# A change to a kernel

A Trainium2 kernel in Tile for eight cores. Each change is traced through the code before it is run; then its result is given, and at the end why.

## The inputs

From the reference program:

~~~python
kernel_name = 'mk_macaron_d1_jaxref_r8_658e68'
_drawn_inputs = setup_float32
def setup_float32(seed: int=0):
    np.random.seed(seed)
    _w = jnp.asarray
    def _L0_attn_setup():
        import jax, jax.numpy as jnp
        import numpy as np
        D_MODEL = 128
        N_HEADS = 16
        HEAD_DIM = D_MODEL // N_HEADS
        SCALE = HEAD_DIM ** (-0.5)
        def apply_rotary(x):
            seq_len = x.shape[-2]
            freqs = 10000.0 ** (jnp.arange(0, HEAD_DIM, 2.0, dtype=jnp.float32) / HEAD_DIM)
            t = jnp.arange(seq_len, dtype=jnp.float32)
            angles = t[:, None] * freqs[None, :]
            sin = jnp.sin(angles)[None, None]
            cos = jnp.cos(angles)[None, None]
            x1, x2 = (x[..., ::2], x[..., 1::2])
            return jnp.concatenate([x1 * cos - x2 * sin, x2 * cos + x1 * sin], axis=-1)
        key = jax.random.key(0)
        ks = jax.random.split(key, 5)
        B, T = (2, 256)
        std = D_MODEL ** (-0.5)
        return {'x': jax.random.normal(ks[0], (B, T, D_MODEL), dtype=jnp.float32), 'qkv_w': jax.random.normal(ks[1], (D_MODEL, 3 * D_MODEL), dtype=jnp.float32) * std, 'qkv_b': jnp.zeros((3 * D_MODEL,), dtype=jnp.float32), 'out_w': jax.random.normal(ks[2], (D_MODEL, D_MODEL), dtype=jnp.float32) * std, 'out_b': jnp.zeros((D_MODEL,), dtype=jnp.float32)}
    _L0_attn_in = _L0_attn_setup()
    def _L0_ffn_setup():
        import jax, jax.numpy as jnp
        import numpy as np
        B, T, C = (4, 256, 128)
        E, F, K = (8, 256, 2)
        key = jax.random.key(0)
        k0, k1, k2, k3 = jax.random.split(key, 4)
        s = lambda d: 1.0 / np.sqrt(d)
        x = jax.random.normal(k0, (B, T, C), dtype=jnp.float32)
        Wr = jax.random.normal(k1, (E, C), dtype=jnp.float32) * s(C)
        W1 = jax.random.normal(k2, (E, 2 * F, C), dtype=jnp.float32) * s(C)
        W2 = jax.random.normal(k3, (E, C, F), dtype=jnp.float32) * s(F)
        return {'x': x, 'Wr': Wr, 'W1': W1, 'W2': W2}
    _L0_ffn_in = _L0_ffn_setup()
    _d = {'L0_attn_x': _L0_attn_in['x'], 'L0_attn_qkv_w': _L0_attn_in['qkv_w'], 'L0_attn_qkv_b': _L0_attn_in['qkv_b'], 'L0_attn_out_w': _L0_attn_in['out_w'], 'L0_attn_out_b': _L0_attn_in['out_b'], 'L0_ffn_Wr': _L0_ffn_in['Wr'], 'L0_ffn_W1': _L0_ffn_in['W1'], 'L0_ffn_W2': _L0_ffn_in['W2']}
    _x0 = _d['L0_attn_x']
    _d['L0_attn_x'] = jax.random.normal(jax.random.fold_in(jax.random.key(0), 1), (4, 1024, 128), dtype=_x0.dtype)
    del _x0
    return _d
def setup_float32(seed=0):
    import zlib
    import numpy as np
    out = dict(_drawn_inputs(seed))
    spreads = {'L0_attn_qkv_b': (0.0, 0.1), 'L0_attn_out_b': (0.0, 0.1)}
    factors = {}
    for name, (base, spread) in spreads.items():
        noise = np.random.default_rng([zlib.crc32(name.encode()), seed]).standard_normal(out[name].shape)
        drawn = base * np.exp(spread * noise) if base else spread * noise
        out[name] = jnp.asarray(drawn.astype(out[name].dtype))
    for name, factor in factors.items():
        out[name] = (out[name] * factor).astype(out[name].dtype)
    return out
def setup_inputs():
    return {k: jnp.asarray(v).astype(jnp.bfloat16) for k, v in setup_float32(0).items()}
~~~

## The kernel

This version passes the check below. Parts that the changes do not touch are left out, as marked.

~~~python
from contextlib import ExitStack
import numpy as np
import ml_dtypes
import concourse.bass as bass
import concourse.tile as tile
from concourse import mybir
from concourse.mybir import EngineType
from concourse.libnrt import (
    TRN2_NUM_CORES_PER_NODE,
    PhysicalAddress,
    get_dma_mask_from_physical,
    logical_to_physical_core_id,
)
from concourse.kernels.custom_comms.operand import DstId, remote_transfer
AF = mybir.ActivationFunctionType
ALU = mybir.AluOpType
BF = mybir.dt.bfloat16
F32 = mybir.dt.float32
I32 = mybir.dt.int32
NODE = TRN2_NUM_CORES_PER_NODE
GROUP = [list(range(8))]
SCALE = 8.0 ** -0.5
SAFE = 64.0
def input_shard_spec():
    return {"L0_attn_x": (("core_a", "core_b"), "hbm", None)}
def host_consts():
# ... lines 27 to 32 left out
    for half in range(2):
        tok = half * 512 + (4 * np.arange(128)[None, :] + np.arange(4)[:, None]).reshape(-1)
        for p in range(128):
            s, i = (p % 8) // 4, p % 4
            tab[half, p, 0] = cos[tok, i]
            tab[half, p, 1] = sin[tok, i] * (-1.0 if s == 0 else 1.0)
    ident = np.eye(128).astype(ml_dtypes.bfloat16)
    mask = np.zeros((128, 16), f32)
    for p in range(128):
        mask[p, p // 8] = 1.0
    return tab, ident, mask
def phys_of(arm, rank):
    first = arm.logical - arm.logical % 8
    return logical_to_physical_core_id(first + rank, arm.node_id_4, trn_type="TRN2")
def kernel(tc, ins, outs):
# ... lines 48 to 54 left out
    tab_d = nc.inline_tensor(tab_np, name="ropetab")
    ident_d = nc.inline_tensor(ident_np, name="ident")
    mask_d = nc.inline_tensor(mask_np, name="hmask")
    pid = nc.sync.partition_id()
# ... lines 59 to 63 left out
    QG = [(0, 0), (0, 1), (1, 0), (1, 1)]
    OG = [(0, 1), (1, 2), (3, 1)]
    with ExitStack() as st:
        cp = st.enter_context(tc.sbuf_pool(name="const", bufs=1))
        wp = st.enter_context(tc.sbuf_pool(name="work", bufs=2))
        cur = {}
        last_sil = []
        def psum_phase(a, b):
            if "st" in cur:
                cur["st"].close()
            cur["st"] = ExitStack()
            for tags in (a, b):
                pool = cur["st"].enter_context(tc.psum_pool(name="ps", bufs=1, reuse_waits="tile"))
                for tag, bufs in tags.items():
                    cur[tag] = (pool, bufs)
            cur["map"] = {}
            for tags in (a, b):
                for tag, bufs in tags.items():
                    if tag in "gc":
                        cur[tag][0].tile([128, 512], F32, name=tag, bufs=bufs)
        def slot(tag, shape, dt):
            tag = cur["map"].get(tag, tag)
            pool, bufs = cur[tag]
            return pool.tile(shape, dt, name=tag, bufs=bufs)
        def order(after, before):
            tc.add_manual_dep(
                after.ins, before.ins.name, mybir.DependencyInfo(mybir.DependencyClass.NoSync, mybir.DependencyReason.DATA)
            )
        def drain(gen):
            while True:
                try:
                    next(gen)
                except StopIteration as end:
                    return end.value
        yp = st.enter_context(tc.psum_pool(name="yp", bufs=1, reuse_waits="tile"))
        psum_phase({"g": 2, "c": 2}, {"v": 2})
        xb = cp.tile([128, 4, 128], BF, name="xb")
        nc.sync.dma_start(out=xb[:], in_=x[0].rearrange("(p t) c -> p t c", t=4))
        ident = cp.tile([128, 128], BF, name="ident")
        nc.scalar.dma_start(out=ident[:], in_=ident_d[:, :])
        wrn = cp.tile([8, 128], BF, name="wrn")
        nc.scalar.dma_start(out=wrn[:], in_=wr[:, :])
        w1T = [cp.tile([128, 2, 2, 2, 128], BF, name=f"w1T{k}") for k in range(4)]
        w2T = [cp.tile([128, 8, 128], BF, name=f"w2T{b}") for b in range(2)]
        w1f = w1.rearrange("e f c -> (e f) c")
        w2f = w2.rearrange("e c f -> (e c) f")
        def load_w1(k):
            nc.sync.dma_start_transpose(
                out=w1T[k][:].rearrange("p e v b f -> p (e v b f)"), in_=w1f[k * 1024 : (k + 1) * 1024, :]
            )
        def load_w2(b):
            nc.sync.dma_start_transpose(out=w2T[b][:].rearrange("p e c -> p (e c)"), in_=w2f[:, b * 128 : (b + 1) * 128])
# ... lines 116 to 121 left out
        Qm = [cp.tile([128, 16, 256], BF, name=f"Qm{g}") for g in range(2)]
        for g in range(2):
            nc.gpsimd.memset(Qm[g][:].bitcast(F32), 0.0)
        wqkv = cp.tile([128, 384], BF, name="wqkv")
        nc.gpsimd.dma_start(out=wqkv[:], in_=qkv_w[:, :])
        brow = cp.tile([1, 512], BF, name="brow")
        nc.gpsimd.dma_start(out=brow[:, 0:384], in_=qkv_b[None, :])
        nc.gpsimd.dma_start(out=brow[:, 384:512], in_=out_b[None, :])
        tab = cp.tile([128, 2, 512], F32, name="tab")
        nc.sync.dma_start(out=tab[:], in_=tab_d[bass.ds(pid % 2, 1), :, :, :].rearrange("o p a n -> p (o a) n"))
        bvc = cp.tile([128, 1], BF, name="bvc")
        nc.sync.dma_start(out=bvc[:], in_=qkv_b[256:384].rearrange("(p o) -> p o", o=1))
        hmask = cp.tile([128, 16], F32, name="hmask")
        nc.gpsimd.dma_start(out=hmask[:], in_=mask_d[:, :])
        wo = cp.tile([128, 128], BF, name="wo")
        nc.gpsimd.dma_start(out=wo[:], in_=out_w[:, :])
        def w1s(e, v, b):
            return w1T[e // 2][:, e % 2, v, b, :]
        def w2s(e, b):
            return w2T[b][:, e, :]
        epst = cp.tile([128, 1], F32, name="epst")
        nc.vector.memset(epst[:], 1e-5)
        mhalf = cp.tile([128, 4], F32, name="mhalf")
        nc.vector.memset(mhalf[:], -0.5)
        onec = cp.tile([128, 1], BF, name="onec")
        nc.vector.memset(onec[:], 1.0)
        ones = cp.tile([1, 128], BF, name="ones")
        nc.vector.memset(ones[:], 1.0)
        zeros = cp.tile([128, 512], BF, name="zeros")
        nc.vector.memset(zeros[:], 0.0)
        wrT = cp.tile([128, 8], BF, name="wrT")
        x1 = [cp.tile([128, 2, 128], F32, name=f"x1_{g}") for g in range(2)]
        x2 = [cp.tile([128, 1, 128], F32, name=f"x2_{q}") for q in range(4)]
        res = [cp.tile([128, nt, 128], BF, name=f"res{o}") for o, (_, nt) in enumerate(OG)]
        gath = [cp.tile([128, 8, nt * 128], BF, name=f"gath{o}") for o, (_, nt) in enumerate(OG)]
        KT = [[cp.tile([128, 256], BF, name=f"KT{s}{g}") for g in range(2)] for s in range(2)]
        VA = [[cp.tile([128, 2, 16, 9], BF, name=f"VA{s}{g}") for g in range(2)] for s in range(2)]
        o_n = [cp.tile([128, 1, 128], BF, name=f"o_n{q}") for q in range(4)]
        for g in range(2):
            nc.gpsimd.memset(VA[0][g][:], 1.0)
        identq = cp.tile([128, 2, 128], BF, name="identq")
        def warm(k, tag, after=None, n=256):
            w = yp.tile([128, n], F32, name=tag)
            for _ in range(k):
                mm = nc.tensor.matmul(w[:], lhsT=zeros[:, 0:128], rhs=zeros[:, 0:n], start=True, stop=True)
                if after is not None:
                    order(mm, after)
            return mm
        def act_table(func, after):
            d = wp.tile([1, 1], F32, name="dummy")
            cur["table"] = nc.scalar.activation(d[:], after, func)
            return cur["table"]
        def rsqrt(var, nt, how, table=AF.Silu, after=None):
            r = wp.tile([128, nt], F32, name="rs_r")
            if how == "act":
                cur["sqrt"] = sq = nc.scalar.activation(r[:], var, AF.Sqrt, bias=epst[:], scale=1.0)
                if after is not None:
                    order(sq, after)
                act_table(table, r[0:1, 0:1])
                r2 = wp.tile([128, nt], F32, name="rs_r2")
                nc.vector.reciprocal(out=r2[:], in_=r[:])
                return r2
            cur["pow"] = nc.gpsimd.tensor_tensor(out=r[:], in0=var, in1=mhalf[:, 0:nt], op=ALU.pow)
            return r
        stats_pow = []
        for i in range(6):
            st_ = cp.tile([128, 2, 9], F32, name=f"stats_pow{i}")
            nc.gpsimd.memset(st_[:, :, 6:8], 0.0)
            nc.gpsimd.memset(st_[:, :, 8:9], 128e-5)
            stats_pow.append(st_)
        def layernorm_T(*args, **kw):
            return drain(layernorm_gen(*args, **kw))
        def layernorm_gen(src, nt, name, how, table=AF.Silu, after=None, keep=None):
            eps_stats = how == "pow"
            stats = stats_pow.pop(0) if eps_stats else wp.tile([128, nt, 6], F32, name="stats")
            width = 9 if eps_stats else 6
            mv = wp.tile([128, nt, 2], F32, name="mv")
# ... lines 199 to 211 left out
            for g in range(nt // w):
                xn = wp.tile([128, w, 128], BF, name="xn")
                pt = slot("c", [128, w * 128], BF)
                for i in range(w):
                    t = w * g + i
# ... lines 217 to 219 left out
                    )
                    tr = nc.tensor.transpose(pt[:, i * 128 : (i + 1) * 128], xn[:, i, :], ident[:])
                    cur["firsttr" if i == 0 else "tr"] = tr
                    cur["tr3"] = tr
                    if "score" in cur:
                        order(tr, cur["score"])
                xnT = keep or wp.tile([128, w * 128], BF, name=f"xnT{name}", bufs=2)
                cur["xnT"] = nc.vector.tensor_copy(out=xnT[:], in_=pt[:])
                outs_.append(xnT)
            return outs_
        def router(xnTs, nt, dtype=BF):
            lg = slot("c", [128, nt, 8], F32)
            for t in range(nt):
                cur["lg"] = nc.tensor.matmul(
                    lg[:, t, :], lhsT=xnTs[t // 2][:, (t % 2) * 128 : (t % 2) * 128 + 128], rhs=wrT[:], start=True, stop=True
                )
            if "score" in cur:
                order(cur["lg"], cur["score"])
            top = wp.tile([128, nt, 8], F32, name="top")
            for t in range(nt):
                nc.vector.max(out=top[:, t, :], in_=lg[:, t, :])
            ssum = wp.tile([128, nt], F32, name="ssum")
            nc.vector.tensor_add(out=ssum[:], in0=top[:, :, 0], in1=top[:, :, 1])
            th = wp.tile([128, nt, 8], F32, name="th")
# ... lines 244 to 248 left out
            mask = wp.tile([128, nt, 8], F32, name="mask")
# ... lines 250 to 255 left out
            rw = wp.tile([128, nt, 8], dtype, name="rw" if dtype == BF else "rwf", bufs=3)
            cur["rw"] = nc.vector.scalar_tensor_tensor(out=rw[:], in0=th[:], scalar=1.0, in1=mask[:], op0=ALU.add, op1=ALU.mult)
            if dtype == F32:
                cur["rwf"] = cur["rw"]
                rb = wp.tile([128, nt, 8], BF, name="rwb16")
# ... lines 261 to 263 left out
        def start_y(nt, resid, ytag):
            n = nt * 128
            y = yp.tile([128, nt, 128], F32, name=ytag)
            if resid is not None:
                cur["ystart"] = nc.tensor.matmul(y[:], lhsT=ident[:], rhs=resid, start=True, stop=False, skip_group_check=True)
            else:
                cur["ystart"] = nc.tensor.matmul(
                    y[:].rearrange("p t c -> p (t c)"), lhsT=zeros[:, 0:128], rhs=zeros[:, 0:n], start=True, stop=False,
                    skip_group_check=True,
                )
            return y
        def scale_x(xnT, nt, rw, native, path, rtag, k, name="xs", after=None, keep=None):
            n = nt * 128
            epk = 512 // n
            xs = keep or wp.tile([128, epk, n], BF, name=f"{name}{k}")
            rwb = slot(rtag, [128, epk, n], F32)
            for i in range(epk):
                e = epk * k + i
                for t in range(nt):
                    mm = nc.tensor.matmul(
                        rwb[:, i, t * 128 : (t + 1) * 128], lhsT=rw(t, e).to_broadcast([128, 128]),
                        rhs=identq[:, 0 if native else 1, :], start=True, stop=True,
                    )
                    if after is not None:
                        order(mm, after)
            xb2 = xnT[:, None, :].to_broadcast([128, epk, n])
            if path == "dve":
                nc.vector.tensor_tensor(out=xs[:], in0=rwb[:], in1=xb2, op=ALU.mult)
            else:
                rws = wp.tile([128, epk, n], BF, name="rws", bufs=4)
# ... lines 294 to 299 left out
        def gate_group(xnT, nt, g, name, after=None, tag="g"):
            epg, n = 2 // nt, nt * 128
            gp = slot(tag, [128, epg, 2, n], F32)
            for i in range(epg):
                for b in range(2):
                    cur["gate"] = mm = nc.tensor.matmul(
                        gp[:, i, b, :], lhsT=w1s(epg * g + i, 1, b), rhs=xnT[:], start=True, stop=True
                    )
                    if after is not None:
                        order(mm, after)
            sil = wp.tile([128, epg, 2, n], BF, name=f"{name}{g}", bufs=1)
            last_sil.append(nc.scalar.activation(sil[:], gp[:], AF.Silu))
            return sil
        def val_group(xs, nt, g, sil, path, spare=None, after=None):
            epg, n = 2 // nt, nt * 128
            epk = 4 // nt
            vp = yp.tile([128, epg, 2, n], F32, name=spare) if spare == "y" else slot(spare or "v", [128, epg, 2, n], F32)
# ... lines 317 to 322 left out
            act = wp.tile([128, epg, 2, n], BF, name="actg", bufs=8)
            if path == "dve":
                cur["act"] = nc.vector.tensor_mul(out=act[:], in0=vp[:], in1=sil[:])
            else:
                vs = wp.tile([128, epg, 2, n], BF, name="vs", bufs=8)
# ... lines 328 to 330 left out
            return act
        def down_group(y, nt, g, act, last=False, after=None):
            epg = 2 // nt
            for i in range(epg):
                e = epg * g + i
                for b in range(2):
                    for t in range(nt):
                        cur["down"] = nc.tensor.matmul(
                            y[:, t, :], lhsT=act[:, i, b, t * 128 : (t + 1) * 128], rhs=w2s(e, b),
                            start=False, stop=(last and b == 1), skip_group_check=True,
                        )
                        if after is not None:
                            order(cur["down"], after)
        def ffn_units(xnT, nt, xs, y):
            n = nt * 128
            epk = 512 // n
            def hidden(e, bs):
                nb = len(bs)
                gv = slot("m", [128, 2, nb, n], F32)
                for i, b in enumerate(bs):
# ... lines 351 to 353 left out
                act = wp.tile([128, nb, n], BF, name="act", bufs=4)
                sil = wp.tile([128, nb, n], BF, name="sil", bufs=4)
                tg = wp.tile([128, nb, n], F32, name="tg", bufs=4)
# ... lines 357 to 360 left out
            def down(e, bs, act):
                for i, b in enumerate(bs):
                    for t in range(nt):
                        nc.tensor.matmul(
                            y[:, t, :], lhsT=act[:, i, t * 128 : (t + 1) * 128], rhs=w2s(e, b),
                            start=False, stop=(e == 7 and b == 1), skip_group_check=True,
                        )
            return hidden, down
        def ffn_bg(xnT, nt, rw, ytag, box):
            nk = 2 * nt
            xs = []
            for k in range(2):
                xs.append(scale_x(xnT, nt, rw, False, "dve", "m", k))
                yield
            y = start_y(nt, None, ytag)
            hidden, down = ffn_units(xnT, nt, xs, y)
            prev = []
            for u in range(16 // (3 - nt)):
                e, bs = (u // 2, [u % 2]) if nt == 2 else (u, [0, 1])
                prev.append((e, bs, hidden(e, bs)))
                if len(prev) > 2:
                    down(*prev.pop(0))
                yield
                if u in (1, 5) and len(xs) < nk:
                    xs.append(scale_x(xnT, nt, rw, False, "dve", "m", len(xs)))
                    yield
            for p in prev:
                down(*p)
            box.append(y)
            yield
        wab = cp.tile([128, 2, 2, 16, 2, 4], BF, name="wab")
        bab = cp.tile([128, 4], F32, name="bab")
        browp = cp.tile([1, 2, 2, 16, 2, 4], BF, name="browp")
        def prep_qkv():
            for j in range(2):
                src = wqkv[:, 128 * j : 128 * j + 128].rearrange("c (h i s) -> c h s i", i=4, s=2)
                nc.gpsimd.tensor_copy(out=wab[:, j, 0], in_=src)
                for s in range(2):
                    nc.gpsimd.tensor_copy(out=wab[:, j, 1, :, s, :], in_=src[:, :, 1 - s, :])
        def prep_brow(after):
            for j in range(2):
                src = brow[:, 128 * j : 128 * j + 128].rearrange("c (h i s) -> c h s i", i=4, s=2)
                order(nc.gpsimd.tensor_copy(out=browp[:, j, 0], in_=src), after)
                for s in range(2):
                    order(nc.gpsimd.tensor_copy(out=browp[:, j, 1, :, s, :], in_=src[:, :, 1 - s, :]), after)
        def prep_bias():
            pb = slot("c", [128, 4], F32)
            for j in range(4):
                mm = nc.tensor.matmul(
                    pb[:, j : j + 1], lhsT=browp[:, j // 2, j % 2].rearrange("c h s i -> c (h s i)"), rhs=ones[0:1, 0:1],
                    start=True, stop=True,
                )
                order(mm, pe["last"])
            return nc.vector.tensor_copy(out=bab[:], in_=pb[:])
        bb = cp.tile([128, 128], F32, name="bb")
        def prep_out_bias():
            pb = slot("c", [128, 128], F32)
            for k, (lhsT, rhs) in enumerate([(bvc[:].to_broadcast([128, 128]), wo[:]), (ones[:], brow[:, 384:512])]):
                mm = nc.tensor.matmul(pb[:], lhsT=lhsT, rhs=rhs, start=(k == 0), stop=(k == 1))
                order(mm, pe["last"])
            cur["bb"] = nc.scalar.copy(out=bb[:], in_=pb[:])
        def residual(grp, y):
            cur["x1"] = nc.vector.tensor_tensor(
                out=x1[grp][:], in0=y[:], in1=bb[:, None, :].to_broadcast([128, 2, 128]), op=ALU.add
            )
        qrs = [cp.tile([128, 256], BF, name=f"qr{g}") for g in range(2)]
        def mask_q(grp, heads):
            for h in heads:
                cur["masked"] = nc.vector.tensor_scalar(
                    out=Qm[grp][:, h, :], in0=qrs[grp][:], scalar1=hmask[:, h : h + 1], scalar2=None, op0=ALU.mult
                )
        def spread_q(grp, heads):
            for h in heads:
                nc.sync.dma_start(out=Qm[grp][8 * h : 8 * h + 8, h, :], in_=qrs[grp][8 * h : 8 * h + 8, :])
        def qkv(grp, y):
            (layer,) = yield from layernorm_gen(
                lambda t: y[:, t, :], 2, "2", "pow"
            )
            if grp == 0:
# ... lines 440 to 444 left out
            def values():
                vps = slot("c", [128, 2, 128], F32)
                for t in range(2):
                    cur["vmm"] = nc.tensor.matmul(
                        vps[:, t, :], lhsT=layer[:, t * 128 : (t + 1) * 128], rhs=wqkv[:, 256:384], start=True, stop=True
                    )
                copy = nc.scalar.copy if grp == 0 else nc.vector.tensor_copy
                cur["va"] = copy(out=VA[0][grp][:, :, :, 0:8], in_=vps[:].rearrange("p t (h d) -> p t h d", d=8))
            for j in (1, 0):
# ... lines 454 to 459 left out
                for k in range(2):
                    tt = wp.tile([128, 256], F32, name=f"ab{k}")
# ... lines 462 to 465 left out
                    if grp == 1 and j == 0:
                        order(stt, cur["va"])
                    ab.append(tt)
                if j == 1:
                    kt = nc.vector.tensor_add(out=KT[0][grp][:], in0=ab[0][:], in1=ab[1][:])
# ... lines 471 to 507 left out
        def collect(grps):
            return tc.collective(
                replica_groups=GROUP, shared_outs=[gath[o][:] for o in grps], sems=len(grps), alternate_barrier_sems=True
            )
        def gather(cc, grp, sem):
# ... lines 513 to 524 left out
                    )
                ])
                if r == 0:
                    cc.wait_inc(sem, 64, acquire=[gt[:]])
        accs = {}
        def start_acc(q, nt):
            acc = yp.tile([128, nt, 16, 9], F32, name="a")
            mm = nc.tensor.matmul(
                acc[:].rearrange("p q h d -> p (q h d)"), lhsT=zeros[:, 0:128], rhs=zeros[:, 0 : nt * 144],
                start=True, stop=False, skip_group_check=True,
            )
            order(mm, cur["score"])
            for t in range(nt):
                accs[q + t] = (acc, t)
        def attn_chunks(q, nt, blocks):
            return [(q, nt, kts, h, 8 // len(kts) // nt, last) for (kts, last) in blocks for h in range(0, 16, 8 // len(kts) // nt)]
        def scores(ch):
            q, nt, kts, h, nh, last = ch
            grp, t0 = QG[q]
            n = nt * 128
            sp = slot("s", [128, len(kts), nh, n], F32)
            for k, (s, kg, kt) in enumerate(kts):
                cur["score"] = nc.tensor.matmul(
                    sp[:, k, :, :], lhsT=KT[s][kg][:, kt * 128 : kt * 128 + 128],
                    rhs=Qm[grp][:, h : h + nh, t0 * 128 : t0 * 128 + n], start=True, stop=True,
                )
            return sp
        def expo(sp):
            p = wp.tile([128, 1024], BF, name="p", bufs=4)
            cur["exp"] = nc.scalar.activation(p[:], sp[:].rearrange("p k i n -> p (k i n)"), AF.Exp, scale=SCALE)
            return p
        def pv(ch, p):
            q, nt, kts, h0, nh, last = ch
            for i in range(nh):
                h = h0 + i
                for k, (s, kg, kt) in enumerate(kts):
                    for qt in range(nt):
                        c = ((nh * k + i) * nt + qt) * 128
                        cur["pv"] = nc.tensor.matmul(
                            accs[q + qt][0][:, accs[q + qt][1], h, :], lhsT=p[:, c : c + 128],
                            rhs=VA[s][kg][:, kt, h, :], start=False, stop=(last and k == len(kts) - 1), skip_group_check=True,
                        )
        normed = set()
        def normalise(q):
            normed.add(q)
            acc, t = accs[q]
            a = acc[:, t]
            rc = wp.tile([128, 16], F32, name="rc")
            nc.vector.reciprocal(out=rc[:], in_=a[:, :, 8])
            last = nc.vector.tensor_mul(
                out=o_n[q][:].rearrange("p q (h d) -> p (q h) d", d=8), in0=a[:, :, 0:8],
                in1=rc[:, :, None].to_broadcast([128, 16, 8]),
            )
            return last
        def run_attention(chunks, gens, before, after):
            ss = {0: scores(chunks[0]), 1: scores(chunks[1])}
            for i, ch in enumerate(chunks):
                if ch[0] not in accs:
                    start_acc(ch[0], ch[1])
                before.get(i, lambda: None)()
                p = expo(ss.pop(i))
                if i + 2 < len(chunks):
                    ss[i + 2] = scores(chunks[i + 2])
                for gen in gens(i):
                    next(gen, None)
                pv(ch, p)
                after.get(i, lambda ss: None)(ss)
            return p
        def out_proj(q):
            drain(out_proj_gen(q))
        def out_proj_gen(q):
            grp, t0 = QG[q]
            nt = 1
            pt = slot("c", [128, nt * 128], BF)
            for t in range(nt):
                order(nc.tensor.transpose(pt[:, t * 128 : (t + 1) * 128], o_n[q][:, t, :], ident[:]), cur["score"])
            oT = wp.tile([128, nt * 128], BF, name="oT")
            nc.vector.tensor_copy(out=oT[:], in_=pt[:])
            yield
            if q < 2:
                yield
            ap = slot("c", [128, nt, 128], F32)
            for t in range(nt):
                cur["proj"] = nc.tensor.matmul(
                    ap[:, t, :], lhsT=oT[:, t * 128 : (t + 1) * 128], rhs=wo[:], start=True, stop=True, skip_group_check=True
                )
            order(cur["proj"], cur["score"])
            nc.vector.tensor_add(out=x2[q][:], in0=ap[:], in1=x1[grp][:, t0 : t0 + nt, :])
        xnT_keep = {q: cp.tile([128, 128], BF, name=f"xnT_keep{q}") for q in (1, 2)}
        xs_keep = {q: [cp.tile([128, 4, 128], BF, name=f"xs_keep{q}{k}") for k in range(2)] for q in (1, 2)}
        vs_keep = {q: [cp.tile([128, 2, 2, 128], BF, name=f"vs_keep{q}{g}") for g in range(4)] for q in (1, 2)}
        x2_keep = cp.tile([128, 2, 128], F32, name="x2_keep")
        ident32 = cp.tile([128, 128], F32, name="ident32")
        def front_half(q, keep, box):
            nt = 1
            while q not in normed:
                yield
            if q < 2:
                yield
            yield from out_proj_gen(q)
            (xnT,) = yield from layernorm_gen(lambda t: x2[q][:, t, :], nt, "3", "pow", keep=xnT_keep[q] if keep else None)
            yield
            yield
            rw = router([xnT], nt)
            rwf = lambda t, e: rw[:, t, e : e + 1]
            box.extend([xnT, rwf])
            yield
            yield
            if keep:
                nc.gpsimd.tensor_copy(out=x2_keep[:, q - 1, :], in_=x2[q][:, 0, :])
                for k in range(2):
                    scale_x(xnT, nt, rwf, True, "dve", "m", k, keep=xs_keep[q][k])
                    yield
                for g in range(4):
                    vp = slot("m", [128, 2, 2, 128], F32)
                    for i in range(2):
                        for b in range(2):
                            e = 2 * g + i
                            nc.tensor.matmul(
                                vp[:, i, b, :], lhsT=w1s(e, 0, b), rhs=xs_keep[q][e // 4][:, e % 4, :], start=True, stop=True
                            )
                    nc.vector.tensor_copy(out=vs_keep[q][g][:], in_=vp[:])
                    yield
        done = []
        def back(q, ytag, ys):
            box = []
            yield from front_half(q, False, box)
            while q > len(done):
                yield
            yield from ffn_bg(box[0], 1, box[1], ytag, ys)
        def add_res(o, q, y, t=0):
            return nc.vector.tensor_add(out=res[o][:, t : t + 1, :], in0=y, in1=x2[q][:])
        flag = cp.tile([1, 1], I32, name="flag")
        def check_scores():
            bd = cp.tile([128, 16, 8], BF, name="bd")
            first = nc.vector.tensor_copy(out=bd[:], in_=hmask[:, :, None].to_broadcast([128, 16, 8]))
            order(first, cur["qr"])
            am = cp.tile([128, 6], F32, name="am")
            for i, src in enumerate([KT[0][0], KT[0][1], KT[1][0], KT[1][1], qrs[0], qrs[1]]):
                red = nc.vector.tensor_reduce(
                    out=am[:, i : i + 1], in_=src[:], axis=mybir.AxisListType.X, op=ALU.max, apply_absolute_value=True
                )
                order(red, cur["qr"])
                yield
            mx = cp.tile([128, 2], F32, name="mx")
            nc.vector.tensor_reduce(out=mx[:, 0:1], in_=am[:, 0:4], axis=mybir.AxisListType.X, op=ALU.max)
            nc.vector.tensor_reduce(out=mx[:, 1:2], in_=am[:, 4:6], axis=mybir.AxisListType.X, op=ALU.max)
            sq = cp.tile([128, 2], BF, name="sq")
            nc.vector.tensor_mul(out=sq[:], in0=mx[:], in1=mx[:])
            yield
            nrm = slot("m", [128, 2], F32)
            nc.tensor.matmul(nrm[:], lhsT=bd[:].rearrange("p h d -> p (h d)"), rhs=sq[:], start=True, stop=True)
            nr = cp.tile([128, 2], F32, name="nr")
            nc.vector.tensor_copy(out=nr[:], in_=nrm[:])
            ok = cp.tile([128, 1], BF, name="ok")
# ... lines 680 to 687 left out
        o_max = [cp.tile([128, 32, 8], BF, name=f"o_max{g}") for g in range(2)]
        def attention_with_max():
            keys = [(s_, kg) for s_ in range(2) for kg in range(2)]
            for g in range(2):
                qv = Qm[g][:].rearrange("p h (t n) -> p (h t) n", t=2)
                with tc.For_i(0, 32) as i:
# ... lines 694 to 696 left out
                    m2 = wp.tile([128, 2], F32, name="half_max")
# ... lines 698 to 701 left out
                    m = wp.tile([128, 1], F32, name="row_max")
                    nc.vector.tensor_reduce(out=m[:], in_=m2[:], axis=mybir.AxisListType.X, op=ALU.max)
                    nm = wp.tile([128, 1], F32, name="neg_max")
                    nc.vector.tensor_scalar(out=nm[:], in0=m[:], scalar1=-SCALE, scalar2=None, op0=ALU.mult)
                    p = wp.tile([128, 2, 512], BF, name="p_max")
                    for j in range(2):
                        nc.scalar.activation(p[:, j, :], sp[j][:], AF.Exp, bias=nm[:], scale=SCALE)
                    pf = p[:].rearrange("p i n -> p (i n)")
                    pt = slot("m", [128, 1024], BF)
                    for k in range(8):
                        nc.tensor.transpose(pt[:, k * 128 : k * 128 + 128], pf[:, k * 128 : k * 128 + 128], ident[:])
                    pT = wp.tile([128, 1024], BF, name="pT")
                    nc.vector.tensor_copy(out=pT[:], in_=pt[:])
                    acc = yp.tile([128, 9], F32, name="y")
                    for k in range(8):
                        s_, kg = keys[k // 2]
                        nc.tensor.matmul(
                            acc[:], lhsT=pT[:, k * 128 : k * 128 + 128],
                            rhs=VA[s_][kg][:, k % 2, bass.ds(h, 1), :].rearrange("p o d -> p (o d)"),
                            start=(k == 0), stop=(k == 7), skip_group_check=True,
                        )
                    rc = wp.tile([128, 1], F32, name="rc_max")
# ... lines 724 to 729 left out
        def guard(ss):
            nc.gpsimd.tensor_copy(out=ident32[:], in_=ident[:])
            safe = nc.values_load(flag[0:1, 0:1], engines=engines, min_val=0, max_val=128)
            with tc.If(safe < 128, preferred_fallthrough_block=False):
                attention_with_max()
                for g in range(2):
                    for t in range(2):
                        oc = wp.tile([128, 128], BF, name="oc")
                        nc.vector.tensor_copy(
                            out=oc[:].rearrange("p (h d) -> p h d", d=8),
                            in_=o_max[g][:].rearrange("p (h t) d -> p t h d", t=2)[:, t],
                        )
                        pt = slot("m", [128, 128], BF)
                        nc.tensor.transpose(pt[:], oc[:], ident[:])
                        oT = wp.tile([128, 128], BF, name="oT_max")
                        nc.vector.tensor_copy(out=oT[:], in_=pt[:])
                        ap = slot("m", [128, 128], F32)
                        nc.tensor.matmul(ap[:], lhsT=oT[:], rhs=wo[:], start=True, stop=True)
                        nc.vector.tensor_add(out=x1[g][:, t, :], in0=ap[:], in1=x1[g][:, t, :])
                for sp in ss.values():
                    nc.vector.memset(sp[:], 0.0)
                nc.vector.memset(accs[0][0][:, :, :, 0:8], 0.0)
                nc.vector.memset(accs[0][0][:, :, :, 8:9], 1.0)
                for g in range(2):
                    nc.vector.memset(Qm[g][:].bitcast(F32), 0.0)
                for s_ in range(2):
                    for g in range(2):
                        nc.vector.memset(VA[s_][g][:, :, :, 0:8], 0.0)
        prep_qkv()
        warm(17, "y")
        xn1 = layernorm_T(lambda t: xb[:, t, :], 4, "1", "act")
        for i in range(2):
            scaled_ident = nc.vector.tensor_scalar(
                out=identq[:, i, :], in0=ident[:], scalar1=0.25 / (1 + i), scalar2=None, op0=ALU.mult
            )
            order(scaled_ident, cur["xnT"])
        pt = slot("c", [128, 8], BF)
        nc.tensor.transpose(pt[:], wrn[:], ident[0:8, 0:8])
        nc.vector.tensor_copy(out=wrT[:], in_=pt[:])
        plain1 = [[xn1[g][:, None, :].to_broadcast([128, 2, 256])] * 4 for g in range(2)]
        pe = {"last": None}
        acts, sils = [{}, {}], [{}, {}]
        def gates(grp, g):
            sils[grp][g] = gate_group(xn1[grp], 2, g, "silAB"[0:3] + "AB"[grp], pe["last"])
            pe["last"] = cur["gate"]
        def vals(grp, g, path, spare=None):
            acts[grp][g] = val_group(plain1[grp], 2, g, sils[grp][g], path, spare, pe["last"])
            pe["last"] = cur["val"]
        def pair_downs(hs, e0, tag, after):
            ye = slot(tag, [128, 2, 2, 128], F32)
            for i in range(2):
                for t in range(2):
                    for b in range(2):
                        cur["down"] = nc.tensor.matmul(
                            ye[:, i, t, :], lhsT=hs[i](b, t), rhs=w2s(e0 + i, b), start=(b == 0), stop=(b == 1),
                            skip_group_check=True,
                        )
                        order(cur["down"], after)
            return ye
        def native(act):
            return [lambda b, t, i=i: act[i][:, 0, b, t * 128 : (t + 1) * 128] for i in range(2)]
        def rw_pair(grp, e0, n):
            return rw1[:, 2 * grp : 2 * grp + 2, e0 : e0 + n].rearrange("p t e -> p e t")[:, :, :, None].to_broadcast([128, n, 2, 128])
        def scale_dve(ye, grp, k, i0=0, n=2):
            ys = wp.tile([128, n, 2, 128], BF, name=f"ys{grp}{k}{i0}", bufs=1)
            cur["ys"] = nc.vector.tensor_tensor(out=ys[:], in0=ye[:, i0 : i0 + n], in1=rw_pair(grp, 2 * k + i0, n), op=ALU.mult)
            cur["ysap"] = ys[:]
            return [ys[:, i] for i in range(n)]
        def scale_act(ye, grp, k, i0=0, n=2):
            res_ = []
            for i in range(i0, i0 + n):
                ys = wp.tile([128, 2, 128], BF, name=f"ysa{grp}{k}{i}", bufs=1)
                for t in range(2):
                    e = 2 * k + i
                    nc.scalar.activation(ys[:, t, :], ye[:, i, t, :], AF.Copy, scale=rwf1[:, 2 * grp + t, e : e + 1])
                res_.append(ys[:])
            return res_
        def combine1(y, yss, tanh, last, after):
            for j, ys in enumerate(yss):
                cur["comb"] = nc.tensor.matmul(
                    y[:], lhsT=identq[:, 1 if tanh else 0, :], rhs=ys, start=False, stop=(last and j == len(yss) - 1),
                    skip_group_check=True,
                )
                order(cur["comb"], after)
# ... lines 814 to 816 left out
        rwf1 = cp.tile([128, 4, 8], F32, name="rwf1")
        nc.vector.tensor_copy(out=rwf1[:], in_=rw1[:])
        ye, ysl = {}, []
        def downsA(k):
            ye[k] = pair_downs(native([acts[0][2 * k], acts[0][2 * k + 1]]), 2 * k, "ccvv"[k], pe["last"])
            pe["last"] = cur["down"]
        def valsA(g):
            vals(0, g, "pool" if g in (1, 3) else "dve", "y" if g in (2, 5) else None)
            if g == 3:
                prep_brow(cur["act"])
                return cur["vs"]
# ... lines 828 to 834 left out
        yA = start_y(2, xb[:, 0:2, :], "a")
        order(cur["ystart"], pe["last"])
        for k in range(4):
            downsA(k)
        ysl = [scale_act(ye[0], 0, 0), scale_dve(ye[1], 0, 1), scale_act(ye[2], 0, 2), scale_dve(ye[3], 0, 3)]
        def combineA(k):
            combine1(yA, ysl[k], False, k == 3, pe["last"])
            pe["last"] = cur["comb"]
        combineA(0)
# ... lines 844 to 858 left out
        bias = prep_bias()
        actB.append(cur["act"])
        for g in (4, 5):
            gates(1, g)
        drain(qkv(0, yA))
        exchange(0)
        order(cur["firsttr"], pe["last"])
# ... lines 866 to 870 left out
        for g in (2, 3):
            vals(1, g, "pool")
            actB.append(cur["act"])
        pe["last"] = cur["qk"]
        for g in (6, 7):
# ... lines 876 to 878 left out
        order(cur["va"], cur["table"])
        for m in actB[1:]:
            order(m, pow2)
        ysB = []
        for k in range(2):
            ye = pair_downs(native([acts[1][2 * k], acts[1][2 * k + 1]]), 2 * k, "v", v2)
            scale_dve(ye, 1, k)
            ysB.append(cur["ysap"])
            order(cur["ys"], masked)
        pair_sum = wp.tile([128, 2, 2, 128], BF, name="pair_sum", bufs=1)
        nc.gpsimd.tensor_tensor(out=pair_sum[:], in0=ysB[0], in1=ysB[1], op=ALU.add)
        def front1():
            yB = yp.tile([128, 2, 128], F32, name="y")
            for g in range(4, 8):
                pe["last"] = cur["score"]
                vals(1, g, "dve", "m")
                yield
            ye = pair_downs(native([acts[1][4], acts[1][5]]), 4, "m", cur["score"])
            scale_dve(ye, 1, 2)
            both = wp.tile([128, 2, 2, 128], BF, name="both", bufs=1)
            nc.vector.tensor_tensor(out=both[:], in0=pair_sum[:], in1=cur["ysap"], op=ALU.add)
            yield
            ye = pair_downs(native([acts[1][6], acts[1][7]]), 6, "m", cur["score"])
            ys = scale_dve(ye, 1, 3)
            yield
            order(
                nc.tensor.matmul(yB[:], lhsT=ident[:], rhs=xb[:, 2:4, :], start=True, stop=False, skip_group_check=True),
                cur["score"],
            )
            combine1(yB, [both[:, i] for i in range(2)], False, False, cur["score"])
            yield
            combine1(yB, ys, False, True, cur["score"])
            yield
            yield from qkv(1, yB)
            exchange(1)
            yield
        def kts(*blocks):
            return [(s, kg, kt) for s, kg in blocks for kt in range(2)]
        psum_phase({"s": 2}, {"m": 2})
        cur["map"] = {"c": "m", "v": "m"}
        every = [(kts((0, 0), (0, 1)), False), (kts((1, 0), (1, 1)), True)]
        chunks = attn_chunks(0, 2, [(kts((0, 0)), False), (kts((1, 0)), False)])
        nF = len(chunks)
        chunks += attn_chunks(0, 1, [(kts((0, 1)), False), (kts((1, 1)), True)])
        chunks += attn_chunks(1, 1, [(kts((0, 1), (1, 1)), True)])
        for q in (2, 3):
            chunks += attn_chunks(q, 1, every)
        bg, chk = front1(), check_scores()
        def later(q):
            box = []
            yield from back(q, "y", box)
            add_res(0, q, box[0][:])
            with collect([0]) as cc:
                gather(cc, 0, cc.sems[0])
            done.append(q)
        kept = []
        def last_kept():
            yield from front_half(2, True, [])
            kept.append(2)
        b0, b1, b2 = later(0), front_half(1, True, []), last_kept()
        def gens(i):
            if i < nF - 2:
                return [bg]
            if i < nF + 8:
                return [chk, chk]
            active = [b0, b1, b2] if i % 2 or i > nF + 40 or i < nF + 22 else [b0, b2]
            return active if i < nF + 44 or i == nF + 47 or not kept else active + [keep_warm()]
        def keep_warm():
            w = slot("m", [128, 256], F32)
            for _ in range(2):
                nc.tensor.matmul(w[:], lhsT=zeros[:, 0:128], rhs=zeros[:, 0:256], start=True, stop=True)
            yield
        def check(ss):
            drain(chk)
            guard(ss)
        yT_box = []
        def start_yT():
            yT = yp.tile([128, 2, 128], F32, name="y")
            mm = nc.tensor.matmul(yT[:], lhsT=ident32[:], rhs=x2_keep[:], start=True, stop=False, skip_group_check=True)
            order(mm, cur["score"])
            yT_box.append(yT)
        p = run_attention(
            chunks, gens, {nF - 2: lambda: drain(bg), len(chunks) - 1: start_yT},
            {nF + 5: check, **{i: (lambda ss, q=q: normalise(q)) for q, i in enumerate((nF + 7, nF + 15, nF + 31))}},
        )
        for b in (b0, b1, b2):
            drain(b)
        yT = yT_box[0]
        order(act_table(AF.Silu, epst[0:1, 0:1]), cur["exp"])
        normalise(3)
        psum_phase({"g": 2, "c": 2}, {"v": 2})
        last_pv = cur["pv"]
        order_T = [(2, 0), (2, 1), (1, 0), (1, 1), (2, 2), (2, 3), (1, 2), (1, 3)]
        cur["gate"] = last_pv
        silT = [gate_group(xnT_keep[q], 1, g, f"silT{q}", cur["gate"]) for q, g in order_T[:2]]
        out_proj(3)
        cur["gate"] = cur["proj"]
        for n in range(2, 8):
            q, g = order_T[n]
            silT.append(gate_group(xnT_keep[q], 1, g, f"silT{q}", cur["gate"], "ggvvggvv"[n]))
            if n == 6:
                gate6 = cur["gate"]
        last_gate = cur["gate"]
        (xnT,) = layernorm_T(lambda t: x2[3][:, t, :], 1, "3", "pow")
        var3, pow3 = cur["var"], cur["pow"]
        actT = []
        for n, (q, g) in enumerate(order_T):
            act = wp.tile([128, 1, 2, 2, 128], BF, name=f"actT{n}")[:, 0]
            eng = nc.gpsimd if n in (0, 3) else nc.vector
            m = eng.tensor_mul(out=act[:], in0=vs_keep[q][g][:], in1=silT[n][:])
            if n in (1, 2):
                order(m, var3)
                order(cur["xn"], m)
            elif n == 3:
                order(m, pow3)
            elif n == 0:
                order(pow3, m)
            elif n == 4:
                order(m, cur["xn"])
                order(cur["xnT"], m)
            else:
                order(m, cur["xnT"])
            actT.append(act)
        lastT = m
        def down_t(n, after, last=False):
            q, g = order_T[n]
            down_group(yT[:, q - 1 : q, :], 1, g, actT[n], last, after)
        down_t(0, gate6)
        order(cur["tr3"], cur["down"])
        order(cur["tr3"], last_gate)
        for n in (1, 2):
            down_t(n, cur["tr3"])
        down_t(4, cur["down"])
        sil = [gate_group(xnT, 1, 0, "silC", cur["down"])]
        rw, rw16 = router([xnT], 1, F32)
        order(cur["lg"], cur["gate"])
        down_t(3, cur["lg"])
        sil.append(gate_group(xnT, 1, 1, "silC", cur["down"]))
        y = yp.tile([128, 128], F32, name="a")
        yE = {}
        plain = [xnT[:, None, :].to_broadcast([128, 4, 128])] * 2
        def combine(g):
            for e in (2 * g, 2 * g + 1):
                mm = nc.tensor.matmul(
                    y[:], lhsT=ident[:], rhs=ysb[g][:, e % 2, :], start=(e == 0), stop=(e == 5), skip_group_check=True
                )
                order(mm, cur["down"])
            cur["comb"] = mm
        ysb = [wp.tile([128, 2, 128], BF, name=f"ysb{g}") for g in range(4)]
        acts, mul = {}, {}
        def val_c(g, xs=plain, after=None):
            acts[g] = val_group(xs, 1, g, sil[g], "pool" if g == 1 else "dve", None, after)
            mul[g] = cur["act"]
        last_mask, rw_ops = cur["mask"], (cur["rwf"], cur["rw"])
        val_c(0, plain, cur["gate"])
        val_c(1, plain, cur["val"])
        down_t(5, cur["val"])
        sil.append(gate_group(xnT, 1, 2, "silC", cur["down"]))
        order(last_sil[-1], cur["vs"])
        down_t(6, cur["gate"])
        order(lastT, last_mask)
        for m in rw_ops:
            order(m, lastT)
            order(mul[0], m)
        rwb = slot("c", [128, 2, 128], F32)
        xs3 = wp.tile([128, 4, 128], BF, name="xs3")
        for i in range(2):
            rwmm = nc.tensor.matmul(
                rwb[:, i, :], lhsT=rw16[:, 0, 6 + i : 7 + i].to_broadcast([128, 128]), rhs=ident[:], start=True, stop=True
            )
            order(rwmm, cur["down"])
        sil.append(gate_group(xnT, 1, 3, "silC", rwmm))
        down_t(7, cur["gate"], True)
        scaled = nc.vector.tensor_tensor(
            out=xs3[:, 2:4, :], in0=rwb[:], in1=xnT[:, None, :].to_broadcast([128, 2, 128]), op=ALU.mult
        )
        val_c(2, plain, cur["down"])
        res1 = nc.scalar.copy(out=res[1][:], in_=yT[:])
        order(res1, last_sil[-1])
        cc = st.enter_context(collect([1, 2]))
        gather(cc, 1, cc.sems[0])
        def down_c(g):
            yE[g] = slot("ccg"[g], [128, 2, 128], F32)
            for i in range(2):
                for b in range(2):
                    mm = nc.tensor.matmul(
                        yE[g][:, i, :], lhsT=acts[g][:, i, b, :], rhs=w2s(2 * g + i, b), start=(b == 0), stop=(b == 1),
                        skip_group_check=True,
                    )
                    order(mm, cur["val"] if g == 0 else cur["down"])
            cur["down"] = mm
            if g == 2:
                ys = nc.vector.tensor_tensor(
# ... lines 1072 to 1083 left out
        for i in range(2):
            for b in range(2):
                cur["down"] = nc.tensor.matmul(
                    y[:], lhsT=acts[3][:, i, b, :], rhs=w2s(6 + i, b), start=False, stop=False, skip_group_check=True
                )
        combine(1)
# ... lines 1090 to 1094 left out
        with tc.If(pid == 0):
            for o, (q, nt) in enumerate(OG):
                store = nc.sync.dma_start(out=ov[:, :, q * 128 : (q + nt) * 128], in_=gath[o][:])
                if o == 1:
                    tc.add_manual_dep(
# ... lines 1100 to 1102 left out
~~~

## The check

Each version is built for the chip and then run in the instruction-level simulator with its race detector on. The run must end, and the outputs must be finite and agree with the reference within bounds. A version can fail by a data race, a semaphore race, a deadlock, NaN or inf, wrong values, a read of memory that it has not written, or a refusal by the build. The simulator fills memory that was never written with NaN and refuses most reads of bytes that still belong to an earlier tile. Tile gives a tile its slot at its first write; tiles of one tag take their slots in the order in which the code first writes them, while other ready work may be reordered; a deadlock over slots is found when the kernel is built. The race detector takes semaphore waits and drains, with what follows from them, as order. Queue order serves between TensorE's matmuls and transposes, except in the row-tile case below; on another engine it does not order a compute instruction's write after an earlier compute instruction's read, whatever the distance. It also counts as data races, when nothing orders them, two engines on one PSUM bank and 32-partition quadrant, reads included; two matmuls from different row tiles of one tiling mode into one bank and quadrant; and two Pool instructions in which different Q7 cores both read or both write the same 16 partitions, the cores being counted from each operand's start partition. A wait on an engine's compute instruction covers its earlier compute instructions. Most reads of SBUF or PSUM bytes last written under another tensor's name are refused, padding included.

## Change 1, to the kernel above

~~~diff
--- before.py
+++ after.py
@@ -597,7 +597,8 @@
             nt = 1
             pt = slot("c", [128, nt * 128], BF)
             for t in range(nt):
-                order(nc.tensor.transpose(pt[:, t * 128 : (t + 1) * 128], o_n[q][:, t, :], ident[:]), cur["score"])
+                cur["otr"] = nc.tensor.transpose(pt[:, t * 128 : (t + 1) * 128], o_n[q][:, t, :], ident[:])
+                order(cur["otr"], cur["score"])
             oT = wp.tile([128, nt * 128], BF, name="oT")
             nc.vector.tensor_copy(out=oT[:], in_=pt[:])
             yield
@@ -951,19 +952,12 @@
         def check(ss):
             drain(chk)
             guard(ss)
-        yT_box = []
-        def start_yT():
-            yT = yp.tile([128, 2, 128], F32, name="y")
-            mm = nc.tensor.matmul(yT[:], lhsT=ident32[:], rhs=x2_keep[:], start=True, stop=False, skip_group_check=True)
-            order(mm, cur["score"])
-            yT_box.append(yT)
         p = run_attention(
-            chunks, gens, {nF - 2: lambda: drain(bg), len(chunks) - 1: start_yT},
+            chunks, gens, {nF - 2: lambda: drain(bg)},
             {nF + 5: check, **{i: (lambda ss, q=q: normalise(q)) for q, i in enumerate((nF + 7, nF + 15, nF + 31))}},
         )
         for b in (b0, b1, b2):
             drain(b)
-        yT = yT_box[0]
         order(act_table(AF.Silu, epst[0:1, 0:1]), cur["exp"])
         normalise(3)
         psum_phase({"g": 2, "c": 2}, {"v": 2})
@@ -971,7 +965,20 @@
         order_T = [(2, 0), (2, 1), (1, 0), (1, 1), (2, 2), (2, 3), (1, 2), (1, 3)]
         cur["gate"] = last_pv
         silT = [gate_group(xnT_keep[q], 1, g, f"silT{q}", cur["gate"]) for q, g in order_T[:2]]
-        out_proj(3)
+        yT = yp.tile([128, 2, 128], F32, name="y")
+        def start_yT(i, after):
+            mm = nc.tensor.matmul(
+                yT[:, i, :], lhsT=ident32[:], rhs=x2_keep[:, i, :], start=(i == 0), stop=False, skip_group_check=True
+            )
+            order(mm, after)
+            return mm
+        proj3 = out_proj_gen(3)
+        ystart = start_yT(0, cur["gate"])
+        next(proj3)
+        order(cur["otr"], ystart)
+        ystart = start_yT(1, cur["otr"])
+        drain(proj3)
+        order(cur["proj"], ystart)
         cur["gate"] = cur["proj"]
         for n in range(2, 8):
             q, g = order_T[n]
~~~

### Trace

1. The hunks, in order.
 - `out_proj_gen`: the transpose is kept in `cur["otr"]`, still ordered after `cur["score"]`. Tag "c", shapes unchanged.
 - Before `run_attention`: `yT_box`, the whole-tile `start_yT` and its `before` entry at `len(chunks) - 1` go, as does `yT = yT_box[0]`. Tag "y" of `yp`, one F32 matmul of 256 columns.
 - After the first two tail gates: `yT` is made, filled by two F32 matmuls of 128 columns each, with `start=(i == 0)`, interleaved with `out_proj_gen(3)` by `next` and `drain`, plus order edges among `ystart`, `otr` and `proj`.

2. Names and generator trips. `next(proj3)` runs `out_proj_gen(3)` through `pt`, one transpose, the copy into `oT`, and stops at the first `yield`. `cur["otr"]` is by then the transpose of q=3, not an older one from `front_half`. `if q < 2` is false for 3, so `drain(proj3)` runs straight through `ap`, the projection, and the `x2[3]` add, and catches StopIteration. Nothing is emitted twice or skipped. `start_yT` is redefined with two arguments; its old no-argument use in the `before` dictionary is deleted. `yT` is bound before the closure is called, and `down_t` and `res1` read the same name later. This closes.

3. Do the order edges form a cycle? The chain is: last matmul of the second `gate_group` → `ystart` 0 → `otr` → `ystart` 1 → `proj` → gates n=2..7, since `cur["gate"] = cur["proj"]` follows. `otr` also needs `normalise(3)` on VectorE, which needs the last `pv`; that is older than the gates, which are ordered after `last_pv`. Every new edge points to an instruction traced earlier: `ystart` 0 is traced before `next(proj3)`, and `ystart` 1 before `drain(proj3)`. No `ystart` reads anything of `oT`, `ap` or `x2[3]`. There is no cycle.

4. Can the "y" slot block? `yp` has bufs=1. Tag "y" is taken by warm-up, `valsA` spares, `yB`, the fallback's `acc`, then the `back(0, "y", box)` tile, read by `add_res(0, q, box[0][:])`. Formerly `yT` took the slot before the last `expo`; now it takes it after `for b in (b0, b1, b2): drain(b)`, so every older "y" user is traced before it. The tail's later `y` uses "a", not "y". The wait of `ystart` 0 for release is on `add_res`, which depends on nothing in the tail. No deadlock is seen; the slot is taken later than before, with the same predecessor.

5. Are the operands written? `ident32` is copied in `guard`, outside its `tc.If`. `x2_keep[:, q - 1, :]` is copied in `front_half` under `keep`, for q=1 (b1) and q=2 (b2), both drained by then. So i=0 reads q=1's residual and i=1 reads q=2's. `down_t` adds to `yT[:, q - 1 : q, :]`: q=1 to index 0, q=2 to index 1. The pairing agrees with the former 256-column matmul. Both operands are F32 in SBUF, 128 partitions; the output is 128 fp32 columns, 512 bytes per partition, in one bank.

6. Does the split lose data through the written bits? The tile is 2 × 128 × 4 = 1024 bytes, within one 2 KiB bank. On PSUM the Trainium skill states that a matmul with `first_mm` clears the bits of the whole bank on the quadrants it writes, and that a later one without it overwrites where the bit is clear and adds where it is set. Trip i=0: `start=True` clears all 512 columns' bits on partitions 0–127, writes columns 0–127 and sets their bits. Trip i=1: `start=False`, columns 128–255, bits clear, so the old ffn sum left there is overwritten, not added. This is the skill's idiom of one `first_mm` per bank with disjoint columns. Had i=1 also started, column 0–127 bits would be lost; it does not.

7. Could i=1 run before i=0? Their columns are disjoint, but they share one bank of one tile, where Tile gives two TensorE instructions queue order. `order(cur["otr"], ystart)` and `start_yT(1, cur["otr"])` bind i=0 → otr → i=1. The skill says matmuls start and complete in program order, so NoSync edges suffice on this engine. The transpose in between writes the "c" bank, and clears that bank's bits only.

8. Could a down matmul precede its base? The first, `down_t(0, gate6)`, targets index 1 after gate n=6, itself after `proj`, after `ystart` 1. `down_t(1)` is index 1; n=2 is the first at index 0. Later ones are ordered on `tr3`, `cur["down"]` or `cur["lg"]`, all behind `down_t(0)`. Each accumulates with `start=False` on columns whose bits are set. `yT` is only read whole by `res1`, after all downs by data dependence on the tile.

9. Is i=1 a read of an earlier tile's bytes? Its columns 128–255 were not written under `yT`'s name before. The bits there are clear, so the machine overwrites and does not read. An F32 matmul split into passes internally would still find clear bits on its first pass and add afterwards.

10. PSUM races. The last foreign engine on the "y" bank is VectorE's `add_res`; `ystart` 0 makes the first write and carries that release wait, and i=1 follows it on the same queue. Both matmuls use K=128 rows, so there are no differing row tiles. During the split VectorE reads `pt` and ScalarE reads "g" banks, which are other banks. At the end ScalarE reads `yT` after the downs. These close.

11. Space and removed waits. `yp` holds "y" and "a", two banks; "g", "c", "v" at two each make six, eight in all. No SBUF is added. The removed `order(mm, cur["score"])` is replaced by an edge after the gates, which follow `last_pv`. `run_attention` still handles missing keys through `before.get`.

12. Forecast. No fault is found. The riskiest new access is the `start=False` first write of `yT[:, 1, :]`, closed by `start=(i == 0)` on the same bank together with the order edges through `cur["otr"]`. The remaining doubt is the builder's handling of that first write. The change is expected to pass.

Verdict before the run: it passes the check (chance of passing: 87 in 100).

### Result

The version passed the check.

## Why change 1 passed

A near version read memory that it had not written, or went out of bounds:

~~~text
concourse.bass_interp.WorkerFailure: Worker process crashed during simulation: 2 (exit code 1), 7 (exit code 1)
Worker 2 raised RuntimeError: Attempt to read data for sbuf tensor x2_keep_224 (id: 80) accessed memory that's partially uninitialized
(The other workers' errors are in this exception's `raised`, and on stderr.)
~~~

From that version to this one:

~~~diff
--- before.py
+++ after.py
@@ -598,5 +598,6 @@
             pt = slot("c", [128, nt * 128], BF)
             for t in range(nt):
-                order(nc.tensor.transpose(pt[:, t * 128 : (t + 1) * 128], o_n[q][:, t, :], ident[:]), cur["score"])
+                cur["otr"] = nc.tensor.transpose(pt[:, t * 128 : (t + 1) * 128], o_n[q][:, t, :], ident[:])
+                order(cur["otr"], cur["score"])
             oT = wp.tile([128, nt * 128], BF, name="oT")
             nc.vector.tensor_copy(out=oT[:], in_=pt[:])
@@ -952,17 +953,10 @@
             drain(chk)
             guard(ss)
-        yT_box = []
-        def start_yT():
-            yT = yp.tile([128, 2, 128], F32, name="y")
-            mm = nc.tensor.matmul(yT[:], lhsT=ident32[:], rhs=x2_keep[:], start=True, stop=False, skip_group_check=True)
-            order(mm, cur["score"])
-            yT_box.append(yT)
         p = run_attention(
-            chunks, gens, {nF - 2: lambda: drain(bg), len(chunks) - 7: start_yT},
+            chunks, gens, {nF - 2: lambda: drain(bg)},
             {nF + 5: check, **{i: (lambda ss, q=q: normalise(q)) for q, i in enumerate((nF + 7, nF + 15, nF + 31))}},
         )
         for b in (b0, b1, b2):
             drain(b)
-        yT = yT_box[0]
         order(act_table(AF.Silu, epst[0:1, 0:1]), cur["exp"])
         normalise(3)
@@ -972,5 +966,18 @@
         cur["gate"] = last_pv
         silT = [gate_group(xnT_keep[q], 1, g, f"silT{q}", cur["gate"]) for q, g in order_T[:2]]
-        out_proj(3)
+        yT = yp.tile([128, 2, 128], F32, name="y")
+        def start_yT(i, after):
+            mm = nc.tensor.matmul(
+                yT[:, i, :], lhsT=ident32[:], rhs=x2_keep[:, i, :], start=(i == 0), stop=False, skip_group_check=True
+            )
+            order(mm, after)
+            return mm
+        proj3 = out_proj_gen(3)
+        ystart = start_yT(0, cur["gate"])
+        next(proj3)
+        order(cur["otr"], ystart)
+        ystart = start_yT(1, cur["otr"])
+        drain(proj3)
+        order(cur["proj"], ystart)
         cur["gate"] = cur["proj"]
         for n in range(2, 8):
~~~

The easiest place to break is the read of `x2_keep`. `front_half` copies `x2_keep[:, q - 1, :]` only after its projection, layernorm, router and several yields. Tile makes a read wait only for writes already traced, so the reading matmul must be traced after that copy.

The near version calls `start_yT` in the `before` entry at `len(chunks) - 7`. There are 64 chunks and `nF` is 16, so that is chunk 57, nF + 41. `normalise(2)` runs after nF + 31, so `b2` has had nine steps, nF + 32 to nF + 40. The yields inside `layernorm_gen` are left out, but the message, `x2_keep_224` "partially uninitialized", shows the copy was not yet made; likely the q=2 slice, index 1.

Here the entry is gone. `yT` starts after `for b in (b0, b1, b2): drain(b)`, which finishes both copies whatever the yield count. The old kernel relied on the later chunk 63, nF + 47.

The split is sound too: `start=(i == 0)` clears the bank's bits once, and the second matmul overwrites columns 128 to 255 whose bits are clear. That is the PSUM page's idiom of one `first_mm` with disjoint columns; `cur["otr"]` fixes the order.

The trace in hindsight. The forecast was right. Step 5 decided it: it names the writers of both `x2_keep` slices and sees them drained before the read, which is exactly what the near version lacked. Steps 6 to 8 close the split's other risk, the single start and the base preceding the downs. One sentence of step 8 is false: not all later downs are ordered on `tr3`, `cur["down"]` or `cur["lg"]`, since `down_t(5, cur["val"])` waits on a value matmul and `down_t(6, cur["gate"])` and `down_t(7, cur["gate"], True)` wait on gates. Those matmuls read `xnT`, which comes from `tr3`, itself ordered after `down_t(0)`, so the step's conclusion holds. The doubt in step 12 about the builder's handling of the `start=False` first write is settled for this build and simulator run; a chip was not run. For the read of `x2_keep` nothing rested on left-out lines, since the drain makes the unseen yields of `layernorm_gen` irrelevant.

To carry over. When a read of a buffer filled by interleaved generators is moved, count the generator steps taken before the read, or find the drain that finishes the writers. When one accumulating start is split inside a bank and quadrant and the pieces' accumulation groups are open at once, check that only the first-issued piece starts and that the columns are disjoint.
